# A change to a kernel

A Trainium2 kernel in raw Bass. Each change is traced through the code before it is run; then its result is given, and at the end why.

## The inputs

The reference program's inputs, by name, type and shape:

~~~text
x: float32 [128, 64, 256]
adj: float32 [64, 64]
L0_gnn_W1: float32 [512, 256]
L0_gnn_b1: float32 [512]
L0_gnn_g1: float32 [512]
L0_gnn_be1: float32 [512]
L0_gnn_W2: float32 [256, 512]
L0_gnn_b2: float32 [256]
L0_gnn_g2: float32 [256]
L0_gnn_be2: float32 [256]
L1_gnn_Wc: float32 [256, 256]
L1_gnn_bc: float32 [256]
L1_gnn_g1: float32 [256]
L1_gnn_be1: float32 [256]
L1_gnn_Wq: float32 [256, 256]
L1_gnn_Wk: float32 [256, 256]
L1_gnn_Wv: float32 [256, 256]
L1_gnn_Wo: float32 [256, 256]
L1_gnn_bo: float32 [256]
L1_gnn_g2: float32 [256]
L1_gnn_be2: float32 [256]
L1_gnn_W1: float32 [256, 512]
L1_gnn_b1: float32 [512]
L1_gnn_W2: float32 [512, 256]
L1_gnn_b2: float32 [256]
L1_gnn_g3: float32 [256]
L1_gnn_be3: float32 [256]
L2_gnn_Wg0: float32 [256, 256]
L2_gnn_bg0: float32 [256]
L2_gnn_Wg1: float32 [256, 256]
L2_gnn_bg1: float32 [256]
L2_gnn_Wih: float32 [4, 1024, 256]
L2_gnn_Whh: float32 [4, 1024, 256]
L2_gnn_bih: float32 [4, 1024]
L2_gnn_bhh: float32 [4, 1024]
L3_gnn_W: float32 [256, 256]
L3_gnn_a: float32 [512, 1]
~~~

## The kernel

This version passes the check below. Parts that the changes do not touch are left out, as marked.

~~~python
import itertools
from contextlib import ExitStack
import concourse.bass as bass
from concourse import mybir
F32 = mybir.dt.float32
F16 = mybir.dt.float16
ALU = mybir.AluOpType
ACT = mybir.ActivationFunctionType
AX = mybir.AxisListType
P = 128
BATCH, NODES, DIM = 128, 64, 256
HID = 2 * DIM
# ... lines 13 to 17 left out
HT = HID // P
TILE = 512
# ... lines 20 to 22 left out
STREAMS = 2
ROUNDS = TILES // STREAMS
BANKS = 4
# ... lines 26 to 331 left out
def build(nc, x, adj, adj_t, wpack, w3t, cols, rows, out):
    ctx = ExitStack()
    with ctx:
        def sb(name, shape, dt=F32):
            return ctx.enter_context(nc.sbuf_tensor(name, shape, dt))
        def sem(name):
            return ctx.enter_context(nc.semaphore(name))
# ... lines 339 to 362 left out
        hl_a = [sb(f"hl_a_{s}", [P, 2, KT, TILE], F16) for s in range(STREAMS)]
# ... lines 364 to 377 left out
        ps = [ctx.enter_context(nc.psum_tensor(f"ps_{s}", [P, BANKS, 512], F32)) for s in range(STREAMS)]
        h_dram = nc.dram_tensor("h_scratch", [TILES, P, HT, TILE], F32, kind="Internal").ap()
# ... lines 380 to 382 left out
        h_tiles = h_dram.rearrange("(r s) p m n -> r s p m n", s=STREAMS)
        o_tiles = o_dram.rearrange("(r s) p m n -> r s p m n", s=STREAMS)
        def weight(name, k, c0, n):
            at, width = W_AT[name]
            a = at + k * width + c0
            return w_hi[:, a:a + n], w_lo[:, a:a + n]
        def vec(name, m):
            return col[:, C_AT[name][0] + m:C_AT[name][0] + m + 1]
        def vecs(name):
            a, n = C_AT[name]
            return col[:, a:a + n]
        def row_of(name):
            return row[:, ROWS.index(name), :].unsqueeze(1).broadcast_to([P, BLK, DIM])
        def product(o, l, r, first, last):
            nc.tensor.matmul(o, l[0], r[0], start=first, stop=False, skip_group_check=True)
            nc.tensor.matmul(o, l[0], r[1], start=False, stop=False, skip_group_check=True)
            return nc.tensor.matmul(o, l[1], r[0], start=False, stop=last, skip_group_check=True)
        def quarters(to, of, matrix):
            for f in range(KT):
                for c in (slice(0, P // 2), slice(P // 2, P)):
                    for batch in range(P // NODES):
                        n = slice(batch * NODES, (batch + 1) * NODES)
                        mm = nc.tensor.matmul(to(f, batch)[c, :], of(f)[n, c], matrix[n, n], start=True, stop=True)
            return mm
        def keep_clock(bank, count):
            for j in range(count):
                nc.tensor.matmul(bank, w_hi[:, 0:P], w_hi[:, 0:512], start=True, stop=True, skip_group_check=True)
        def zeros_like(ap):
            z = zero[:, 0:1]
            while len(z.shape) < len(ap.shape):
                z = z.unsqueeze(1)
            return z.broadcast_to(list(ap.shape))
        def by_token(s, b):
            return ps[s][:, b:b + 2, :].rearrange("p b (c f) -> p (b c) f", f=DIM)
        def by_feature(s, b):
            return ps[s][:, b:b + KT, :]
        h_in = [sems(f"h_in_{i}") for i in range(2)]
        x3_in = sems("x3_in")
        used = []
        with ExitStack() as pctx:
            def psem(name):
                used.append(pctx.enter_context(nc.semaphore(name)))
                return used[-1]
            def psems(name):
                return [psem(f"{name}_{s}") for s in range(STREAMS)]
            zeroed = psem("zeroed")
            adj_in = psem("adj_in")
            vec_in = psem("vec_in")
            row_in = psem("row_in")
            w_in = [psem(f"w_in_{b}") for b in range(STAGES)]
            unit_hi = psem("unit_hi")
            unit_lo = psem("unit_lo")
            ident_ok = psem("ident_ok")
            step = psem("step")
            rows_ok = psem("rows_ok")
            inv_ok = psem("inv_ok")
            begun = psem("square_begun")
            set_ok = psem("set_ok")
            pow_ok = psem("pow_ok")
            gcn_ps = psem("gcn_ps")
            sq_ps = psem("sq_ps")
            sq_ready = psem("sq_ready")
            x_in, agg_ps, agg_hi, agg_lo, hid_ps, hid_out, hid_stats, hid_stored = (
                psems(n) for n in ("p1_x_in", "agg_ps", "agg_hi", "agg_lo", "hid_ps", "hid_out", "hid_stats", "hid_stored"))
            bn_step, bn_pow = psem("bn1_step"), psem("bn1_pow")
            hid = [pool_mem[s][:, 0:HT * TILE].rearrange("p (m n) -> p m n", m=HT) for s in range(STREAMS)]
            stage = [pool_mem[b][:, HT * TILE:HT * TILE + UNIT] for b in range(STAGES)]
            first_hid = [pool_mem[s][:, HT * TILE:2 * HT * TILE].rearrange("p (m n) -> p m n", m=HT)
                         for s in range(STREAMS)]
            w3t_sb = t[0]
            ones = x1[0][:, 0, 0:P]
            scaled = x1[0][:, 1, 0:P]
            sym = x1[0][0:NODES, 2, 0:NODES]
            powr = x1[0][0:NODES, 3, 0:NODES]
            junk = x1[1][0:NODES, 0, 0:NODES]
            junk_full = x1[1][:, 1, 0:P]
            scaled_row = xb[1][:, :, :]
            tr_part = setup[0:NODES, 0:1]
            inv_tr = setup[0:NODES, 1:2]
            lam_part = setup[0:NODES, 2:4]
            rsum, csum, diag, deg, dinv = (setup[:, 8 + j:9 + j] for j in range(5))
            lam_r, lam_c = setup[:, 13:14], setup[:, 14:15]
            lam_v = setup[:, 16:18]
# ... lines 466 to 472 stand in the diff
                return buf.rearrange('p k (b c n) -> p (k b) c n', c=P // NODES, n=NODES)
            hid_bank = [[2, 3, 0, 1], [2, 0, 1, 2]]
            block = pctx.enter_context(nc.Block())
            @block.sync
            def _(sp):
                sp.wait_ge(zeroed, 2)
                for b in range(2):
                    d = slice(b * NODES, (b + 1) * NODES)
                    sp.dma_start(a_bd[d, d], adj).then_inc(adj_in, 16)
                    sp.dma_start(at_bd[d, d], adj_t).then_inc(adj_in, 16)
                for s in range(STREAMS):
                    sp.dma_start(xa[s][:, :, :], x_tiles[1, s]).then_inc(x_in[s], 16)
                sp.dma_start(stage[0], wpack[:, 0:UNIT]).then_inc(w_in[0], 16)
                sp.dma_start(col[:, :], cols).then_inc(vec_in, 16)
# ... lines 487 to 496 stand in the diff
                def load_x(s, r, tile):
# ... lines 498 to 515 stand in the diff
                    sp.dma_start(first_hid[s], h_tiles[1, s]).then_inc(h_in[1][s], 16)
                for s in range(STREAMS):
                    sp.wait_ge(hid_stored[s], 16 * (ROUNDS - 1) + 1)
            @block.gpsimd
            def _(pool):
                nc.gpsimd.memset(a_bd[:, :], 0.0).then_inc(zeroed, 1)
                nc.gpsimd.memset(at_bd[:, :], 0.0).then_inc(zeroed, 1)
                nc.gpsimd.memset(ident[:, :], 0.0).then_inc(ident_ok, 1)
                nc.gpsimd.memset(ones, 1.0).then_inc(ident_ok, 1)
                nc.gpsimd.memset(nhalf[:, :], -0.5).then_inc(ident_ok, 1)
                nc.gpsimd.memset(zero[:, :], 0.0).then_inc(ident_ok, 1)
                pool.wait_ge(ident_ok, 4)
                nc.gpsimd.memset(sums[:, :], 0.0)
                nc.gpsimd.memset(gbias[:, :, :], 0.0)
                for s in range(STREAMS):
                    nc.gpsimd.memset(stats[s][:, :, 6:8], 0.0)
                    nc.gpsimd.memset(stats[s][:, :, 8:9], DIM * EPS)
                nc.gpsimd.affine_select(out=ident[:, :], in_=ident[:, :], compare_op=ALU.not_equal, fill=1.0, base=0,
                                        pattern=[[-1, P]], channel_multiplier=1).then_inc(ident_ok, 1)
                pool.wait_ge(step, 5)
                nc.gpsimd.tensor_tensor(dinv, deg, nhalf[:, 0:1], ALU.pow).then_inc(pow_ok, 1)
                pool.wait_ge(adj_in, 64)
                nc.gpsimd.tensor_scalar(mask3[:, :], a_bd[:, :], 0.0, MASK_L3, ALU.is_equal, ALU.mult).then_inc(set_ok, 1)
                done = 1
                for b in range(P // NODES):
                    d = slice(b * NODES, (b + 1) * NODES)
                    for twice in range(2):
                        pool.wait_ge(set_ok, done)
                        nc.gpsimd.tensor_scalar(mask1[d, twice * NODES:(twice + 1) * NODES], a_bd[d, d], 0.0, MASK_L1,
                                                ALU.is_le, ALU.mult).then_inc(set_ok, 1)
                        done += 1
                pool.wait_ge(set_ok, done)
                pool.wait_ge(vec_in, 32)
                nc.gpsimd.tensor_tensor(lstm_b[:, :], vecs("bih"), vecs("bhh"), ALU.add).then_inc(set_ok, 1)
                pool.wait_ge(set_ok, done + 1)
                for g in (GATE_I, GATE_F, GATE_O):
                    part = lstm_b[:, :].rearrange("p (w g k) -> p w g k", g=4, k=KT)[:, :, g, :]
                    half = nc.gpsimd.tensor_scalar(part, part, 0.5, None, ALU.mult)
                half.then_inc(set_ok, 1)
                pool.wait_ge(set_ok, done + 2)
                pool.wait_ge(row_in, 16)
                g0 = ROWS.index("bg0")
                nc.gpsimd.tensor_scalar(scaled_row[:, 2:4, :], row[:, g0:g0 + 2, :], WSCALE, None, ALU.mult).then_inc(set_ok, 1)
                done += 3
                pool.wait_ge(set_ok, done)
                for p in (0, 32, 64):
                    one = slice(p, p + 1)
                    nc.gpsimd.tensor_copy(gbias[one, :, :], scaled_row[one, 2:4, :]).then_inc(set_ok, 1)
                    done += 1
                    pool.wait_ge(set_ok, done)
                one = slice(64, 65)
                nc.gpsimd.tensor_tensor(gbias[one, :, :], scaled_row[one, 2:4, :], gbias[one, :, :], ALU.subtract)                    .then_inc(set_ok, 1)
                pool.wait_ge(set_ok, done + 1)
                pool.wait_ge(bn_step, 2 * HT + 1)
                nc.gpsimd.tensor_tensor(small[:, 24:24 + HT], small[:, 16:16 + HT], nhalf[:, 0:HT], ALU.pow)\
                    .then_inc(bn_pow, 1)
            @block.scalar
            def _(act):
                act.wait_ge(ident_ok, 5)
                for s in range(STREAMS):
                    nc.scalar.activation(small[:, 40 + s:41 + s], ident[:, 0:1], ACT.Copy).then_inc(hid_out[s], 1)
                def unit_high(r, b):
                    act.wait_ge(w_in[b], r * 16 + 16)
                    nc.scalar.activation(w_hi[:, bass.ds(r * (STAGES * UNIT) + b * UNIT, UNIT)], stage[b], ACT.Copy,
                                         scale=WSCALE).then_inc(unit_hi, 1)
# ... lines 581 to 593 stand in the diff
                    part = slice(j * P, (j + 1) * P)
                    nc.scalar.copy(sums[0:1, part], SUMS[0:1, :])
                    nc.scalar.copy(sums[64:65, part], SUMS[64:65, :])
                    nc.scalar.copy(sums[32:33, part], SUMS[32:33, :]).then_inc(rows_ok, 1)
# ... lines 598 to 612 stand in the diff
                pe.wait_ge(ident_ok, 5)
                nc.tensor.transpose(GCN, scaled, ident[:, :])
                nc.tensor.matmul(SUMS, ones, at_bd[:, :], start=True, stop=True).then_inc(gcn_ps, 1)
                def square(j, which):
                    pe.wait_ge(sq_ready, j * 3 + 2 + which)
                    pe.sem_inc(begun, 1)
                    if which == 0:
                        nc.tensor.matmul(TR, ones[0:NODES, :], tr_part, start=True, stop=True)
                    nc.tensor.matmul(SQ, powr, powr, start=True, stop=True).then_inc(sq_ps, 1)
                def aggregate(s, n):
                    pe.wait_ge(x_in[s], n * 16)
                    pe.wait_ge(hid_out[s], n * HT - HT + 1)
                    pe.sem_inc(begun, 1)
                    for b in range(BLK):
                        mm = quarters(lambda f, batch: ps[s][:, batch, (f * BLK + b) * NODES:(f * BLK + b + 1) * NODES],
                                      lambda f: xa[s][:, b, f * P:(f + 1) * P], gcn_t)
                    mm.then_inc(agg_ps[s], 1)
                def hidden(s, n, ms):
                    agg = hl_a[s]
                    for m in ms:
                        if m == 0:
                            pe.wait_ge(agg_lo[s], n)
                        if hid_bank[s][m] in hid_bank[s][:m]:
                            pe.wait_ge(hid_out[s], n * HT - HT + 2)
                        for k in range(KT):
                            mm = product(ps[s][:, hid_bank[s][m], :], weight("l0_w1", k, m * P, P),
# ... lines 639 to 655 stand in the diff
                for half in range(2):
                    for kt in range(KT):
                        for ot in range(KT):
                            nc.tensor.matmul(WA[:, half * KT + kt:half * KT + kt + 1], w3t_sb[:, ot, kt * P:(kt + 1) * P],
                                             vec("a", half * KT + ot), start=(ot == 0), stop=(ot == KT - 1))
                hidden(1, ROUNDS, range(HT))
                pe.wait_ge(hid_out[0], ROUNDS * HT + 1)
                keep_clock(ps[0][:, 2, :], 19)
            @block.vector
            def _(dve):
                for s in range(STREAMS):
                    nc.vector.memset(small[:, 42 + s:43 + s], 0.0).then_inc(hid_stats[s], 1)
                    nc.vector.memset(small[:, 44 + s:45 + s], 0.0).then_inc(hid_stored[s], 1)
                    nc.vector.memset(small[:, 46 + s:47 + s], 0.0).then_inc(h_in[0][s], 16)
                def unit_low(r, b):
                    part = bass.ds(r * (STAGES * UNIT) + b * UNIT, UNIT)
# ... lines 672 to 677 stand in the diff
                nc.vector.reduce_sum(csum, at_bd[:, :], axis=AX.X).then_inc(step, 1)
                nc.vector.tensor_tensor_reduce(junk_full, a_bd[:, :], ident[:, :], 1.0, 0.0, ALU.mult, ALU.add,
                                               diag).then_inc(step, 1)
                dve.wait_ge(step, 3)
                nc.vector.scalar_tensor_tensor(deg, rsum, 1.0, csum, ALU.add, ALU.add).then_inc(step, 1)
                dve.wait_ge(step, 4)
                nc.vector.tensor_tensor(deg, deg, diag, ALU.subtract).then_inc(step, 1)
                dve.wait_ge(pow_ok, 1)
                nc.vector.tensor_tensor(junk_full, a_bd[:, :], ident[:, :], ALU.add).then_inc(sq_ready, 1)
                dve.wait_ge(sq_ready, 1)
# ... lines 688 to 693 stand in the diff
                nc.vector.tensor_scalar(sym, sym, 0.5, None, ALU.mult).then_inc(step, 1)
                dve.wait_ge(step, 9)
                nc.vector.tensor_copy(powr, sym).then_inc(step, 1)
                dve.wait_ge(step, 10)
                nc.vector.tensor_tensor_reduce(junk, powr, powr, 1.0, 0.0, ALU.mult, ALU.add, tr_part)\
                    .then_inc(sq_ready, 1)
                dve.wait_ge(rows_ok, HALF)
                for j in range(HALF):
                    part = slice(j * P, (j + 1) * P)
                    nc.vector.tensor_tensor(sums[32:33, part], SUMS[32:33, :], sums[32:33, part], ALU.subtract)
                unit_low(0, 1)
                def square(j, which):
                    dve.wait_ge(sq_ps, j * 2 + which + 1)
                    if which == 0:
                        nc.vector.reciprocal(inv_tr, TR[0:NODES, :]).then_inc(inv_ok, 1)
                        dve.wait_ge(inv_ok, j + 1)
                        nc.vector.tensor_scalar(powr, SQ, inv_tr, None, ALU.mult).then_inc(sq_ready, 1)
                    else:
                        nc.vector.tensor_copy(powr, SQ).then_inc(sq_ready, 1)
# ... lines 713 to 722 stand in the diff
                        st = nc.vector.bn_stats(bnst1[:, m, bass.ds(r * STREAMS + s, 1), :]
                                                .rearrange("p o c -> p (o c)"), hid[s][:, m, :])
                    if HT - 1 in ms:
# ... lines 726 to 747 stand in the diff
                    dve.wait_ge(hid_out[1], (ROUNDS - 1) * HT + m + 2)
                    nc.vector.bn_stats(bnst1[:, m, TILES - 1, :], hid[1][:, m, :]).then_inc(bn_step, 1)
                    dve.wait_ge(bn_step, 2 * m + 1)
                    nc.vector.bn_aggr(small[:, 2 * m:2 * m + 2], bnst1[:, m, :, :].rearrange("p t c -> p (t c)"))\
                        .then_inc(bn_step, 1)
                m_v = small[:, 0:2 * HT].rearrange("p (m c) -> p m c", c=2)
                dve.wait_ge(bn_step, 2 * HT)
                nc.vector.tensor_scalar(small[:, 16:16 + HT], m_v[:, :, 1], EPS, None, ALU.add).then_inc(bn_step, 1)
                dve.wait_ge(bn_pow, 1)
                nc.vector.tensor_tensor(bn1[:, 0, :], vecs("g1"), small[:, 24:24 + HT], ALU.mult).then_inc(bn_step, 1)
                dve.wait_ge(bn_step, 2 * HT + 2)
                nc.vector.tensor_tensor(small[:, 32:32 + HT], m_v[:, :, 0], bn1[:, 0, :], ALU.mult).then_inc(bn_step, 1)
                dve.wait_ge(bn_step, 2 * HT + 3)
                nc.vector.tensor_tensor(bn1[:, 1, :], vecs("be1"), small[:, 32:32 + HT], ALU.subtract).then_inc(bn_step, 1)
        with ExitStack() as pctx:
            aff_act, aff_dve, rel_hi, rel_lo, o_ps, o_out, o_stats, o_stored = (
                sems(n) for n in ("aff_act", "aff_dve", "rel_hi", "rel_lo", "o_ps", "o_out", "o_stats", "o_stored"))
            hid = [hid, first_hid]
            hl = [[hl_a[s], hl_b[s]] for s in range(STREAMS)]
            bn_step = sem("bn2_step")
            bn_pow = sem("bn2_pow")
            set2_ok = sem("set2_ok")
            block = pctx.enter_context(nc.Block())
            @block.sync
            def _(sp):
                for done in used:
                    sp.sem_clear(done)
                def store(s, n):
                    sp.wait_ge(o_out[s], n * KT + 1)
                    sp.dma_start(o_tiles[bass.ds(n - 1, 1), s].rearrange("o p m n -> (o p) m n"), act_in[s][:, :, :])\
                        .then_inc(o_stored[s], 16)
                with sp.Fori(1, ROUNDS // 2) as r:
                    for i in range(2):
                        for s in range(STREAMS):
                            sp.wait_ge(rel_lo[s], (r * 2 + i - 1) * HT)
                            sp.dma_start(hid[i][s], h_tiles[bass.ds(r * 2 + i, 1), s].rearrange("o p m n -> (o p) m n"))\
                                .then_inc(h_in[i][s], 16)
                        for s in range(STREAMS):
                            store(s, r * 2 + i - 1)
                for s in range(STREAMS):
                    sp.dma_start(xa[s][:, :, :], x_tiles[ROUNDS - 1, s]).then_inc(x3_in[s], 16)
                for s in range(STREAMS):
                    store(s, ROUNDS - 1)
                for s in range(STREAMS):
                    sp.wait_ge(o_stored[s], 16 * (ROUNDS - 1) + 1)
            @block.scalar
            def _(act):
                def affine(s, r, i):
                    act.wait_ge(h_in[i][s], r * 16 + 16)
                    nc.scalar.activation(hid[i][s][:, 0, :], hid[i][s][:, 0, :], ACT.Identity, bias=bn1[:, 1, 0:1],
                                         scale=bn1[:, 0, 0:1]).then_inc(aff_act[s], 1)
                def high(s, r, i):
                    act.wait_ge(o_ps[s], r * 2 + i + 1)
                    for m in range(HT):
                        if m == 0:
                            act.wait_ge(aff_act[s], r * 2 + i + 1)
                        else:
                            act.wait_ge(aff_dve[s], (r * 2 + i) * (HT - 1) + m)
                        nc.scalar.activation(hl[s][m // KT][:, 0, m % KT, :], hid[i][s][:, m, :], ACT.Relu)\
                            .then_inc(rel_hi[s], 1)
                def out_bias(s, n):
                    act.wait_ge(o_ps[s], n + 1)
                    act.wait_ge(o_stored[s], n * 16 - 15)
                    act.wait_ge(o_stats[s], n)
                    for m in range(KT):
                        nc.scalar.activation(act_in[s][:, m, :], ps[s][:, m, :], ACT.Identity, bias=vec("b2", m),
                                             scale=UNSCALE).then_inc(o_out[s], 1)
                for s in range(STREAMS):
                    nc.scalar.activation(small[:, 40 + s:41 + s], ident[:, 0:1], ACT.Copy).then_inc(o_out[s], 1)
                affine(0, 0, 0)
                affine(1, 0, 0)
                high(0, 0, 0)
                affine(0, 0, 1)
                high(1, 0, 0)
                with act.Fori(0, ROUNDS // 2 - 1) as r:
                    affine(1, r, 1)
                    high(0, r, 1)
                    out_bias(0, r * 2 + 1)
                    affine(0, r + 1, 0)
                    high(1, r, 1)
# ... lines 828 to 846 left out
            def _(dve):
# ... lines 848 to 851 left out
                def affine(s, r, i):
                    dve.wait_ge(h_in[i][s], r * 16 + 16)
                    for m in range(1, HT):
                        nc.vector.tensor_scalar(hid[i][s][:, m, :], hid[i][s][:, m, :], bn1[:, 0, m:m + 1],
                                                bn1[:, 1, m:m + 1], ALU.mult, ALU.add).then_inc(aff_dve[s], 1)
                def low(s, r, i):
                    for m in range(HT):
                        dve.wait_ge(rel_hi[s], (r * 2 + i) * HT + m + 1)
                        nc.vector.scalar_tensor_tensor(hl[s][m // KT][:, 1, m % KT, :], hid[i][s][:, m, :], 0.0,
                                                       hl[s][m // KT][:, 0, m % KT, :], ALU.max, ALU.subtract)\
                            .then_inc(rel_lo[s], 1)
                def out_stat(s, r):
                    for m in range(KT):
                        dve.wait_ge(o_out[s], r * KT + m + 2)
                        st = nc.vector.bn_stats(bnst2[:, m, bass.ds(r * STREAMS + s, 1), :]
# ... lines 867 to 873 left out
                with dve.Fori(0, ROUNDS // 2 - 1) as r:
# ... lines 875 to 899 left out
                nc.vector.tensor_tensor(w3a[:, 1, :, DIM:DIM + 2], wa_by_k, w3a[:, 0, :, DIM:DIM + 2], ALU.subtract)
# ... lines 901 to 908 left out
                nc.vector.scalar_tensor_tensor(cheb_t[:, :], at_bd[:, :], lam_c, ident[:, :], ALU.mult, ALU.subtract)
# ... lines 910 to 925 left out
                nc.vector.tensor_tensor(bn2[:, 1, :], vecs("be2"), small[:, 32:32 + KT], ALU.subtract).then_inc(bn_step, 1)
            @block.tensor
            def _(pe):
                def second(s, n):
                    pe.wait_ge(o_out[s], n * KT - KT + 1)
                    for k in range(HT):
                        pe.wait_ge(rel_lo[s], n * HT - (HT - 1 - k))
                        half = hl[s][k // KT]
                        for m in range(KT):
                            mm = product(ps[s][:, m, :], weight("l0_w2", k, m * P, P),
                                         (half[:, 0, k % KT, :], half[:, 1, k % KT, :]), k == 0, k == HT - 1)
                    mm.then_inc(o_ps[s], 1)
                keep_clock(ps[0][:, 2, :], 13)
                with pe.Fori(0, ROUNDS) as r:
                    for s in range(STREAMS):
                        second(s, r + 1)
                keep_clock(ps[0][:, 2, :], 24)
        with ExitStack() as pctx:
            def psems(name):
                return [pctx.enter_context(nc.semaphore(f"{name}_{s}")) for s in range(STREAMS)]
# ... lines 946 to 997 left out
            FEAT_DST = {"xp": hl_a, "x1": hl_b, "o": hl_a, "x2": hl_b, "m0": hl_a, "m1": hl_b, "h1": hl_a, "xc": hl_b}
# ... lines 999 to 1008 left out
            def gate_place(s, h, g, m, w):
                c = (g in (GATE_G, GATE_O)) * HTOK + m * w
                return ps[s][:, (BANK_B if g in (GATE_F, GATE_O) else BANK_A)[h], c:c + w]
# ... lines 1012 to 1021 left out
            def tok(s, bank):
                return ps[s][:, bank, :].rearrange("p (b f) -> p b f", f=DIM)
            def fea(s, bank):
                return ps[s][:, bank, :].rearrange("p (k n) -> p k n", k=KT)
            def feat(s, h, which):
                if which in MIX_BANK:
                    first, second = MIX_BANK[which][h]
                    return ps[s][:, first:second + 1:second - first, 0:HTOK].rearrange("p c (k b n) -> p k b c n", k=KT, b=HALF)
# ... lines 1030 to 1037 left out
            def scores_of(s, h):
                return ps[s][:, 2 * h:2 * h + PAIRS, 0:HTOK].rearrange("p q (b k) -> p b q k", b=HALF)
# ... lines 1040 to 1066 left out
            pack_hl = {3: hl_b, 4: hl_a}
# ... lines 1068 to 1070 left out
            def gat_bank(s, h, b):
                return ps[s][:, 2 * h + b, :]
# ... lines 1073 to 1080 left out
            def _(sp):
                def load_o(s, tile):
                    sp.dma_start(act_in[s][:, :, :], o_tiles[bass.ds(tile, 1), s].rearrange("o p m n -> (o p) m n"))\
                        .then_inc(o_in[s], 16)
                def load_x(s, tile):
                    sp.dma_start(xa[s][:, :, :], x_tiles[bass.ds(tile, 1), s].rearrange("o p b d -> (o p) b d"))\
                        .then_inc(x_in[s], 16)
                def store(s, n, tile):
                    for h in range(HALVES):
                        sp.wait_ge(*gat_ok.at(s, n, h, "out"))
                    sp.dma_start(out_tiles[bass.ds(tile, 1), s].rearrange("o p b d -> (o p) b d"), xb[s][:, :, :])\
                        .then_inc(out_stored[s], 16)
                def load_next(s, n):
                    for h in range(HALVES):
                        sp.wait_ge(*tok_ps.at(s, n, h, "y"))
                    load_o(s, n - 1)
                    for h in range(HALVES):
                        sp.wait_ge(*ln_step.at(s, n, h, "l1.t1"))
                    load_x(s, n - 1)
                for s in range(STREAMS):
                    load_next(s, 1)
                for s in range(STREAMS):
                    store(s, 1, ROUNDS - 1)
                with sp.Fori(2, ROUNDS) as n:
                    for s in range(STREAMS):
                        load_next(s, n)
                    for s in range(STREAMS):
                        store(s, n, n - 2)
                for s in range(STREAMS):
                    store(s, ROUNDS, ROUNDS - 2)
                for s in range(STREAMS):
                    sp.wait_ge(out_stored[s], 16 * ROUNDS + 1)
            @block.tensor
            def _(pe):
# ... lines 1115 to 1128 left out
                def mix(s, n, h, src, matrix, which, wait_b):
                    banks = MIX_BANK[which][h]
                    pe.sem_inc(begun, 1)
                    for b in range(HALF):
                        wait_b(b)
                        mm = quarters(lambda f, batch: ps[s][:, banks[batch], (f * HALF + b) * NODES:(f * HALF + b + 1) * NODES],
# ... lines 1135 to 1165 left out
                def rows_of(s, h, src, name, ms, out, wait_hi, wait_lo, with_sums=False):
                    hi, lo = (src[:, c, :, tokens(h)] for c in range(2))
                    for j, m in enumerate(ms):
# ... lines 1169 to 1177 left out
                    for j, m in enumerate(ms):
                        for k in range(KT):
                            wait_lo(j + k)
                            mm = nc.tensor.matmul(out[:, j, :], weight(name, k, m * P, P)[0], lo[:, k, :], start=False,
                                                  stop=j == len(ms) - 1 and k == KT - 1, skip_group_check=True)
# ... lines 1183 to 1191 left out
                def conv(s, n, h):
                    dense(s, h, hl_a[s], h * HTOK, "wc", BANK_A[h], *halves_of(s, n, h, "xp")).then_inc(tok_ps.of(s, h), 1)
# ... lines 1194 to 1218 left out
                def turn_probs(s, n, h):
                    pe.wait_ge(*prob_ok.at(s, n, h, "scaled"))
                    for b in range(HALF):
                        for pair in range(PAIRS):
                            c = (b * PAIRS + pair) * P
                            mm = nc.tensor.transpose(ps[s][:, BANK_A[h], c:c + P], prob[s][h][:, b, pair, :], ident[:, :])
                    mm.then_inc(attn_ps.of(s, h), 1)
                def attend(s, n, h):
# ... lines 1227 to 1229 left out
                    for b in range(HALF):
                        for pair in range(PAIRS):
                            for odd in range(2):
                                for batch in range(BATCHES):
# ... lines 1234 to 1236 left out
                                    mm = nc.tensor.matmul(ps[s][d, banks[batch], c:c + NODES],
# ... lines 1238 to 1241 left out
                def attn_out(s, n, h):
                    dense(s, h, hl_a[s], h * HTOK, "wo", BANK_B[h], *halves_of(s, n, h, "o")).then_inc(tok_ps.of(s, h), 1)
# ... lines 1244 to 1261 left out
                def gcn_first(s, n, h):
                    dense(s, h, hl_a[s], h * HTOK, "wg0", BANK_B[h], *halves_of(s, n, h, "m0"), (sums[:, 0:P], gbias[:, 0, :]))\
# ... lines 1264 to 1389 left out
                keep_clock(ps[1][:, 2, :], 6)
# ... lines 1391 to 1393 left out
            def _(act):
# ... lines 1395 to 1428 left out
                def take_probs(s, n, h):
                    act.wait_ge(*attn_ps.at(s, n, h, "probs"))
                    nc.scalar.copy(prob_tr[s][h], ps[s][:, BANK_A[h], :].rearrange("p (b h n) -> p b h n", b=HALF, h=PAIRS))\
# ... lines 1432 to 1476 left out
                def take_wh(s, n, h):
                    at = 8 + (s * HALVES + h) * HALF * 2
                    act.wait_ge(*gat_ps.at(s, n, h, "wh"))
                    nc.scalar.activation(small[:, at:at + 2 * HALF].rearrange("p (b c) -> p b c", b=HALF),
                                         ps[s][:, 2 * h:2 * h + HALF, DIM:DIM + 2], ACT.Copy, scale=-UNSCALE)\
                        .then_inc(gat_ok.of(s, h), 1)
                    nc.scalar.activation(wh[s][h], ps[s][:, 2 * h:2 * h + HALF, 0:DIM], ACT.Copy, scale=UNSCALE)\
# ... lines 1484 to 1494 left out
                def run(name, s, n):
# ... lines 1496 to 1514 left out
                    elif base.startswith("hid"):
# ... lines 1516 to 1545 left out
            def _(dve):
# ... lines 1547 to 1566 left out
                def ln_apply(s, n, h, j, dst):
                    dve.wait_ge(*ln_rstd.at(s, n, h, j))
                    for b in range(h * HALF, (h + 1) * HALF):
                        nc.vector.tensor_scalar(dst[s][:, b, :], t[s][:, b, :], mv[s][:, b, 0:1], rstd[s][:, b:b + 1],
                                                ALU.subtract, ALU.mult).then_inc(ln_out.of(s, h), 1)
                def ln_centre(s, n, h, j):
                    dve.wait_ge(*ln_mv.at(s, n, h, f"{j}.1"))
                    for b in range(h * HALF, (h + 1) * HALF):
                        nc.vector.scalar_tensor_tensor(t[s][:, b, :], t[s][:, b, :], mv[s][:, b, 0:1],
                                                       row[:, ROWS.index(j), :], ALU.subtract, ALU.mult)\
# ... lines 1577 to 1596 left out
                def low(s, n, h, which):
# ... lines 1598 to 1600 left out
                    nc.vector.tensor_tensor(lo, src, hi, ALU.subtract).then_inc(feat_lo.of(s, h), 1)
# ... lines 1602 to 1616 left out
                def mask_scores(s, n, h):
# ... lines 1618 to 1625 left out
                    nc.vector.tensor_tensor(p, p, by_set(smin, s, h), ALU.subtract).then_inc(smax_ok.of(s, h), 1)
# ... lines 1627 to 1644 left out
                def gelu_low(s, n, h):
                    for pair in range(HT // 2):
                        two = slice(2 * pair, 2 * pair + 2)
                        dve.wait_ge(*gelu_hi.at(s, n, h, f"m{2 * pair + 1}"))
                        nc.vector.tensor_tensor(gelu_hl[s][h][:, 1, two, :], gelu[s][h][:, two, :], gelu_hl[s][h][:, 0, two, :],
                                                ALU.subtract).then_inc(gelu_lo.of(s, h), 1)
# ... lines 1651 to 1677 left out
                def cell_out(s, n, h, c):
# ... lines 1679 to 1688 left out
                    if c in SPLIT:
# ... lines 1690 to 1692 left out
                        nc.vector.tensor_tensor(lo, to, hi, ALU.subtract).then_inc(cell_dve.of(s, h), 1)
                def pack_low(s, n, h, p):
                    for step in range(p):
                        src, hi, lo = pack_views(s, h, p, step)
                        dve.wait_ge(*cell_act.at(s, n, h, f"pack{p}.{step}"))
                        nc.vector.tensor_tensor(lo, src, hi, ALU.subtract).then_inc(cell_dve.of(s, h), 1)
# ... lines 1699 to 1726 left out
                def run(name, s, n):
# ... lines 1728 to 1757 left out
                    elif base.startswith("hid"):
# ... lines 1759 to 1814 left out
~~~

## The check

Each version is built for the chip and then run in the instruction-level simulator with its race detector on. The run must end, and the outputs must be finite and agree with the reference within bounds. A version can fail by a data race, a semaphore race, a deadlock, NaN or inf, wrong values, a read of memory that it has not written, or a refusal by the build. The simulator fills memory that was never written with NaN and refuses most reads of bytes that still belong to an earlier tile.

## Change 1, to the kernel above

~~~diff
--- before.py
+++ after.py
@@ -466,7 +466,8 @@
             wa_f = setup[:, 20:20 + 2 * KT]
             spare = ps[1][:, BANKS - 1, :]
             SQ, TR, LAM, WA = spare[0:NODES, 0:NODES], spare[:, 64:65], spare[:, 66:68], spare[:, 72:72 + 2 * KT]
-            GCN, SUMS = (ps[0][:, BANKS - 1, j * P:(j + 1) * P] for j in range(2))
+            GCN = ps[0][:, BANKS - 1, 0:P]
+            SUMS = ps[1][:, 2, 0:P]
             def aggregated(s):
                 return ps[s][:, 0:2, :].rearrange('p c (j n) -> p j c n', n=NODES)
             def by_batch(buf):
@@ -487,10 +488,6 @@
                 sp.dma_start(stage[1], wpack[:, UNIT:2 * UNIT]).then_inc(w_in[1], 16)
                 sp.dma_start(w3t_sb[:, 0:KT, :], w3t).then_inc(vec_in, 16)
                 sp.dma_start(row[:, :, :], rows.partition_broadcast(P)).then_inc(row_in, 16)
-                def store(s, n):
-                    sp.wait_ge(hid_out[s], n * HT + 1)
-                    sp.dma_start(h_tiles[bass.ds(n, 1), s].rearrange("o p m n -> (o p) m n"), hid[s])\
-                        .then_inc(hid_stored[s], 16)
                 def load_unit(r, b):
                     sp.wait_ge(unit_lo, r * STAGES + b - (STAGES - 1))
                     sp.dma_start(stage[b], wpack[:, bass.ds(r * (STAGES * UNIT) + b * UNIT, UNIT)]).then_inc(w_in[b], 16)
@@ -498,18 +495,17 @@
                     sp.wait_ge(agg_ps[s], r)
                     sp.dma_start(xa[s][:, :, :], x_tiles[bass.ds(tile, 1), s].rearrange("o p b d -> (o p) b d"))\
                         .then_inc(x_in[s], 16)
+                load_x(0, 1, 2)
                 for b in range(STAGES):
                     load_unit(1, b)
-                with sp.Fori(1, ROUNDS - 1) as r:
-                    for s in range(STREAMS):
-                        load_x(s, r, r + 1)
+                load_x(1, 1, 2)
+                with sp.Fori(1, ROUNDS - 2) as r:
                     for s in range(STREAMS):
                         load_unit(r + 1, s)
-                        store(s, r)
-                for s in range(STREAMS):
+                        load_x(s, r + 1, r + 2)
+                for s in range(STREAMS):
+                    load_unit(ROUNDS - 1, s)
                     load_x(s, ROUNDS - 1, 0)
-                for s in range(STREAMS):
-                    store(s, ROUNDS - 1)
                 for s in range(STREAMS):
                     sp.wait_ge(unit_lo, UNITS)
                     sp.wait_ge(hid_stored[s], 17)
@@ -581,13 +577,19 @@
                 def agg_high(s, n):
                     act.wait_ge(agg_ps[s], n)
                     nc.scalar.copy(by_batch(hl_a[s][:, 0, :, :]), aggregated(s)).then_inc(agg_hi[s], 1)
-                def hid_bias(s, n):
-                    act.wait_ge(hid_stored[s], n * 16 - 15)
-                    act.wait_ge(hid_stats[s], n)
-                    for m in range(HT):
+                def hid_bias(s, n, ms):
+                    if 0 in ms:
+                        act.wait_ge(hid_stored[s], n * 16 - 15)
+                        act.wait_ge(hid_stats[s], n)
+                    for m in ms:
                         act.wait_ge(hid_ps[s], n * HT - (HT - 1 - m))
                         nc.scalar.activation(hid[s][:, m, :], ps[s][:, hid_bank[s][m], :], ACT.Identity,
                                              bias=vec("b1", m), scale=UNSCALE).then_inc(hid_out[s], 1)
+                def store(s, n):
+                    act.wait_ge(hid_out[s], n * HT + 1)
+                    nc.scalar.dma_start(h_tiles[bass.ds(n, 1), s].rearrange("o p m n -> (o p) m n"), hid[s])\
+                        .then_inc(hid_stored[s], 16)
+                agg_high(0, 1)
                 unit_high(0, 0)
                 act.wait_ge(step, 7)
                 for j in range(HALF):
@@ -598,15 +600,20 @@
                 unit_high(0, 1)
                 act.wait_ge(vec_in, 32)
                 with act.Fori(0, ROUNDS - 1) as r:
-                    for s in range(STREAMS):
-                        agg_high(s, r + 1)
-                    for s in range(STREAMS):
-                        unit_high(r + 1, s)
-                        hid_bias(s, r + 1)
-                for s in range(STREAMS):
-                    agg_high(s, ROUNDS)
-                for s in range(STREAMS):
-                    hid_bias(s, ROUNDS)
+                    hid_bias(0, r + 1, range(HT // 2))
+                    agg_high(1, r + 1)
+                    unit_high(r + 1, 0)
+                    hid_bias(0, r + 1, range(HT // 2, HT))
+                    store(0, r + 1)
+                    hid_bias(1, r + 1, range(HT // 2))
+                    agg_high(0, r + 2)
+                    unit_high(r + 1, 1)
+                    hid_bias(1, r + 1, range(HT // 2, HT))
+                    store(1, r + 1)
+                hid_bias(0, ROUNDS, range(HT // 2))
+                agg_high(1, ROUNDS)
+                hid_bias(0, ROUNDS, range(HT // 2, HT))
+                hid_bias(1, ROUNDS, range(HT))
             @block.tensor
             def _(pe):
                 pe.wait_ge(step, 6)
@@ -639,17 +646,18 @@
                                          (agg[:, 0, k, :], agg[:, 1, k, :]), k == 0, k == KT - 1)
                         mm.then_inc(hid_ps[s], 1)
                 pe.wait_ge(step, 7)
+                aggregate(0, 1)
+                pe.wait_ge(unit_lo, 1)
                 with pe.Fori(0, ROUNDS - 1) as r:
-                    for s in range(STREAMS):
-                        aggregate(s, r + 1)
                     for s in range(STREAMS):
                         hidden(s, r + 1, range(HT // 2))
                         square(r * STREAMS + s, 0)
+                        aggregate(1 - s, r + 1 + s)
                         hidden(s, r + 1, range(HT // 2, HT))
                         square(r * STREAMS + s, 1)
-                for s in range(STREAMS):
-                    aggregate(s, ROUNDS)
-                hidden(0, ROUNDS, range(HT))
+                hidden(0, ROUNDS, range(HT // 2))
+                aggregate(1, ROUNDS)
+                hidden(0, ROUNDS, range(HT // 2, HT))
                 pe.wait_ge(vec_in, 32)
                 pe.wait_ge(sq_ready, 3 * (SQUARINGS // 2) + 3)
                 nc.tensor.matmul(LAM, ones[0:NODES, :], lam_part, start=True, stop=True)
@@ -672,6 +680,10 @@
                     dve.wait_ge(unit_hi, r * STAGES + b + 1)
                     nc.vector.scalar_tensor_tensor(w_lo[:, part], stage[b], WSCALE, w_hi[:, part], ALU.mult,
                                                    ALU.subtract).then_inc(unit_lo, 1)
+                def agg_low(s, n):
+                    dve.wait_ge(agg_hi[s], n)
+                    nc.vector.tensor_tensor(by_batch(hl_a[s][:, 1, :, :]), aggregated(s), by_batch(hl_a[s][:, 0, :, :]), ALU.subtract)\
+                        .then_inc(agg_lo[s], 1)
                 dve.wait_ge(adj_in, 64)
                 dve.wait_ge(ident_ok, 5)
                 nc.vector.reduce_sum(rsum, a_bd[:, :], axis=AX.X).then_inc(step, 1)
@@ -688,6 +700,7 @@
                 nc.vector.tensor_scalar(scaled, junk_full, dinv, None, ALU.mult).then_inc(step, 1)
                 dve.wait_ge(gcn_ps, 1)
                 nc.vector.tensor_scalar(gcn_t[:, :], GCN, dinv, None, ALU.mult).then_inc(step, 1)
+                agg_low(0, 1)
                 unit_low(0, 0)
                 nc.vector.tensor_tensor(sym, a_bd[0:NODES, 0:NODES], at_bd[0:NODES, 0:NODES], ALU.add).then_inc(step, 1)
                 dve.wait_ge(step, 8)
@@ -713,10 +726,6 @@
                         dve.wait_ge(sq_ready, j * 3 + 4)
                         nc.vector.tensor_tensor_reduce(junk, powr, powr, 1.0, 0.0, ALU.mult, ALU.add, tr_part)\
                             .then_inc(sq_ready, 1)
-                def agg_low(s, n):
-                    dve.wait_ge(agg_hi[s], n)
-                    nc.vector.tensor_tensor(by_batch(hl_a[s][:, 1, :, :]), aggregated(s), by_batch(hl_a[s][:, 0, :, :]), ALU.subtract)\
-                        .then_inc(agg_lo[s], 1)
                 def hid_stat(s, r, ms):
                     for m in ms:
                         dve.wait_ge(hid_out[s], r * HT + m + 2)
@@ -726,22 +735,22 @@
                         st.then_inc(hid_stats[s], 1)
                 with dve.Fori(0, ROUNDS - 1) as r:
                     for s in range(STREAMS):
-                        agg_low(s, r + 1)
-                    for s in range(STREAMS):
+                        hid_stat(s, r, range(1))
+                        square(r * STREAMS + s, 0)
+                        hid_stat(s, r, range(1, HT // 2))
+                        agg_low(1 - s, r + 1 + s)
                         unit_low(r + 1, s)
-                        hid_stat(s, r, range(HT // 2))
-                        square(r * STREAMS + s, 0)
+                        square(r * STREAMS + s, 1)
                         hid_stat(s, r, range(HT // 2, HT))
-                        square(r * STREAMS + s, 1)
-                for s in range(STREAMS):
-                    agg_low(s, ROUNDS)
                 dve.wait_ge(sq_ready, 3 * (SQUARINGS // 2) + 2)
                 nc.vector.tensor_tensor_reduce(junk, sym, powr, 1.0, 0.0, ALU.mult, ALU.add, lam_part[:, 0:1])\
                     .then_inc(pow_ok, 1)
                 dve.wait_ge(pow_ok, 2)
                 nc.vector.tensor_tensor_reduce(junk, ident[0:NODES, 0:NODES], powr, 1.0, 0.0, ALU.mult, ALU.add,
                                                lam_part[:, 1:2]).then_inc(sq_ready, 1)
-                hid_stat(0, ROUNDS - 1, range(HT))
+                hid_stat(0, ROUNDS - 1, range(HT // 2))
+                agg_low(1, ROUNDS)
+                hid_stat(0, ROUNDS - 1, range(HT // 2, HT))
                 dve.wait_ge(hid_stats[0], ROUNDS + 1)
                 dve.wait_ge(hid_stats[1], ROUNDS)
                 for m in range(HT):
~~~

### Trace

1. Hunks in diff order.
 - Views: `GCN` stays in `ps[0]` bank 3, columns 0 to 127. `SUMS` moves to `ps[1]` bank 2.
 - Sync: `store` goes. `load_x` and `load_unit` are reordered over `x_in`, `w_in`, `unit_lo`, `agg_ps`.
 - Scalar: `hid_bias` takes `ms`; `store` now runs here as `nc.scalar.dma_start`; `agg_high(0, 1)` is hoisted; the loop is interleaved.
 - Tensor: `aggregate(0, 1)` and `pe.wait_ge(unit_lo, 1)` come before the loop; each stream aggregates between the other's halves.
 - Vector: `agg_low` is defined earlier, `agg_low(0, 1)` is hoisted, loop and tail are reordered.

2. Constants. HT = 512/128 = 4. The 8192 tokens in tiles of 512 give 16 tiles, so ROUNDS = 8, taking the left-out TILES in that sense. `load_unit(r + 1, s)` uses a stream as a stage, and `used` stages match two buffers, so STAGES = 2 and UNITS = 16.

3. Does anything overwrite `SUMS` early? It is written before `gcn_ps` rises. ACT copies it after step 7; DVE subtracts from it after `rows_ok`. The first other writer of `ps[1]` bank 2 is `hidden(1, 1, ...)` at m = 0, which waits `agg_lo[1] >= 1`. That increment is from `agg_low(1, 1)` in the loop, behind the subtracts on DVE, a strict FIFO queue by the Trainium skill's TensorE page. `aggregate(1, 1)` touches banks 0 and 1 only, and the squares bank 3. Left in `ps[0]` bank 3, SUMS would have met `hidden(0, 1)` at m = 1; the move removes that. `GCN` there is read by the increment that makes step 7, which PE waits for. Closed.

4. Prologue order. DVE reaches step 7 with Pool and PE alone. PE then runs `aggregate(0, 1)`: `x_in[0] >= 16` from the first load, `hid_out[0] >= 1` from ACT's initial copy. ACT `agg_high(0, 1)` follows, DVE `agg_low(0, 1)` follows `agg_hi`, then ACT `unit_high(0, 0)` and DVE `unit_low(0, 0)`. ACT's row copies need step 7, already reached; DVE's `rows_ok` wait is met. No cycle.

5. Weights in the first `hidden(0, 1)`. Before, `agg_lo[0] >= 1` implied both round-0 units. Now it implies neither, and the added wait `pe.wait_ge(unit_lo, 1)` gives unit 0 high and low. Does `l0_w1` fit in it? It spans KT * HID = 1024 columns. PE's next waits are `sq_ready >= 2`, raised before `unit_low(0, 1)`, and those of `aggregate(1, 1)`, which do not involve DVE's weights. So m = 2, 3 have no order after unit 1. If UNIT >= 1024 and `l0_w1` is first, all is covered. If UNIT is smaller, k = 1 columns up to 1023 race with the unit-1 writes. UNIT and `W_AT` are in left-out lines. This remains the one open point; printed lines show no fault. `hidden(1, 1)` waits `agg_lo[1]`, behind both units.

6. PE against PSUM readers, n = r + 1.
 - `hidden(0, n)` m = 0, 1 writes `ps[0]` banks 2, 3. Their last readers were biases of n - 1; PE already passed `aggregate(0, n)` with `hid_out[0] >= 4n - 3`.
 - m = 2, 3 overwrite banks 0, 1 after `agg_lo[0] >= n`, when both ACT and DVE have read them.
 - `aggregate(1, n)` waits `hid_out[1] >= 4n - 3`: all biases of the previous round.
 - `aggregate(0, n + 1)` waits `hid_out[0] >= 4n + 1`: at n = 1 this is 5, all four biases plus the initial one.
 - `hidden(1, n)` at m = 3 reuses bank 2 and waits `4n - 2`, after bias m = 0.
 While PE writes `ps[1]` banks 0, 1, DVE's square reads bank 3. No bank is shared. Closed.

7. Can `agg_high(0, r + 2)` overwrite `hl_a[0]` in use? It waits `agg_ps[0] >= r + 2`; PE issues that aggregate after `hidden(0, r + 1)`, and matmuls complete in program order. DVE's read of the high half was before `agg_lo[0] = r + 1`, which PE waited for. Closed.

8. First trip for deadlock. PE: hidden 0 half, square(0,0), aggregate(1,1), hidden 0 rest, square(0,1), hidden 1 half, square(1,0), aggregate(0,2), rest, square(1,1). ACT: bias 0,1; `agg_high(1,1)`; `unit_high(1,0)`; bias 2,3; store; stream 1 alike. DVE: stat m0, square(0,0), stat m1, `agg_low(1,1)`, `unit_low(1,0)`, square(0,1), stats 2,3. Square counts: `sq_ready` 2, then 3, then 4 and 5; PE waits 2, 3, then 5. DVE's `sq_ps` 1 and 2 come from PE before it needs anything DVE has yet to reach. `unit_high(1,0)` needs `w_in[0] >= 32`, from `load_unit(1, 0)` with `unit_lo >= 1`. No cycle.

9. Sync order. `load_x(0,1,2)` waits `agg_ps[0] >= 1`; units (1,0), (1,1) wait `unit_lo` 1, 2, both made before DVE's loop. `load_x(1,1,2)` waits `agg_ps[1] >= 1`, trip 0. In `Fori(1, 6)`, r = 1: unit (2,0) waits 3, `load_x(0,2,3)` waits `agg_ps[0] >= 2` (trip 0, stream 1), unit (2,1) waits 4, `load_x(1,2,3)` waits `agg_ps[1] >= 2` (trip 1, before ACT needs unit (3,0)). Middle trip r = 3: unit (4,0) waits 7, made in DVE trip 2, and ACT wants it in trip 3. Last r = 5 loads tile 7. The tail loads units 7 at `unit_lo` 13, 14 and tile 0 at `agg_ps >= 7`, which trips 5 and 6 give. Eight x loads per stream reach 128, as `aggregate(s, 8)` needs. Closed.

10. The moved store. ACT waits `hid_out[s] >= 4n + 1`, exactly its own four biases, so issue order is not relied on. It writes `h_tiles[n]`, n = 1 to 7, as before. An ACT-issued plain F32 copy is HWDGE, legal in the Trainium skill's DMA page. `hid_bias(s, n + 1)` waits `16n + 1`, so one store per semaphore is in flight: n = 1 gives 17, n = 7 gives 113, which is both the last bias's wait and sync's final wait. `hid_stats >= n` is met by 1 plus one per finished round.

11. Sync's early read of `h_tiles[1, s]` waits `hid_stored[s] >= 17`. Could store 2's increments fill that count? Store 2 follows a bias that waited 17, so no. `first_hid` aliases `stage`, released by `unit_lo >= 16`.

12. Tail. PE: half of hidden 0, `aggregate(1, 8)` with `hid_out[1] >= 29`, rest, LAM after `sq_ready >= 45`: 2 + 42 from 14 squares, plus the `lam_part` increment. DVE makes 45 before its stats, then `agg_low(1, 8)`; ACT's `agg_high(1, 8)` needs only biases 0, 1 and the aggregate. PE `hidden(1, 8)` follows. `hid_stats[0] >= 9` is 1 + 8. `keep_clock` on `ps[0]` bank 2 waits 33. Closed.

13. Weighing. All printed counts, banks and buffers agree. The riskiest new access is PE's read of `l0_w1` in `hidden(0, 1)`, closed by `pe.wait_ge(unit_lo, 1)` if unit 0 holds the 1024 columns; otherwise a data race would be met first. A pass is forecast.

Verdict before the run: it passes the check (chance of passing: 77 in 100).

### Result

The version passed the check. It also gave the right result on a Trainium2 chip.

## Why change 1 passed

A near version failed with a data race:

~~~text
PsumBankConflict: PSUM bank conflict (core 0): PE WRITE(ps_1) and the earlier Activation READ(ps_1) both use PSUM bank 7, partitions 0-31, and nothing orders them: the earlier instruction is Activation instruction #8 and engine PE is only synchronized with Activation instructions through #4.
Prior Instruction I-191 : ACT TensorCopy out=[dt.float16@sums_set+128:[[256, 1], [1, 128]]] in=[dt.float32@ps_1_set+1664:[[2048, 1], [1, 128]]] 
[cut]
~~~

From that version to this one:

~~~diff
--- before.py
+++ after.py
@@ -468,5 +468,5 @@
             SQ, TR, LAM, WA = spare[0:NODES, 0:NODES], spare[:, 64:65], spare[:, 66:68], spare[:, 72:72 + 2 * KT]
             GCN = ps[0][:, BANKS - 1, 0:P]
-            SUMS = spare[:, P:2 * P]
+            SUMS = ps[1][:, 2, 0:P]
             def aggregated(s):
                 return ps[s][:, 0:2, :].rearrange('p c (j n) -> p j c n', n=NODES)
~~~

The weak place is `SUMS`. ACT copies it in three-row groups, and DVE subtracts from it only after `dve.wait_ge(rows_ok, HALF)`. DVE raises `sq_ready` to 2 before that wait, so `square(0, 0)` may start on PE while ACT is still copying.

The near version put `SUMS` in `spare`, `ps[1]` bank 3, where `TR` and `SQ` lie. Its message reports ACT reading `ps_1_set+1664`: 1664 = 3*512 + 128, the near version's `SUMS`. The destination `sums_set+128` is the j = 1 copy. Counted from 1, ACT #4 is `unit_high(0, 0)` and #8 is that copy, so PE was ordered only through the unit that `unit_lo` covers. The message does not name the PE instruction; likely it is the `TR` or `SQ` matmul of `square(0, 0)`.

`SUMS = ps[1][:, 2, 0:P]` removes this. The first later writer of that bank is `hidden(1, 1, ...)` at m = 0, which waits `agg_lo[1] >= 1`. `agg_low(1, 1)` needs `agg_hi[1]`, which ACT raises after its copies, and stands behind DVE's subtracts. The Trainium skill's TensorE page calls ACT and DVE strict FIFO. The rule that two engines must be ordered on one bank and quadrant comes from its PSUM page and the message.

The trace in hindsight. The forecast was right. Step 3 decided it: it found the `agg_lo[1]` guard and that squares use `ps[1]` bank 3, though it never named `sq_ready` 2 preceding `rows_ok` as the danger in that bank.

Step 4 is false in "DVE reaches step 7 with Pool and PE alone": DVE also waits `adj_in >= 64`, four loads issued by sync, which need only Pool's `zeroed`. The conclusion of no cycle stands.

Steps 2, 5 and 12 rest on left-out values: TILES and STAGES; UNIT and `W_AT`; SQUARINGS. The simulator pass settles step 5's doubt for the checker: no race was found on `l0_w1` behind `pe.wait_ge(unit_lo, 1)`.

To carry over. When work is hoisted ahead of a PSUM scratch tile's readers, list the next PE writer of each candidate bank and check that the semaphore it waits on is raised after every ACT and DVE read of the scratch.
